# A change to a kernel

A Trainium2 kernel in raw Bass. Each change is traced through the code before it is run; then its result is given, and at the end why.

## The inputs

From the reference program:

~~~python
kernel_name = 'mk_gnn_resnorm_d2_gnn_r8_4d85a6'
~~~

The reference program's inputs, by name, type and shape:

~~~text
x: float32 [6250, 128]
src: int32 [200000]
dst: int32 [200000]
L0_gnn_W: float32 [128, 128]
L0_gnn_att: float32 [1, 4, 64]
L1_gnn_linA_w: float32 [3, 128, 256]
L1_gnn_linA_b: float32 [3, 128]
L1_gnn_linB_w: float32 [3, 1, 128]
L1_gnn_linB_b: float32 [3, 1]
L1_gnn_lin_w: float32 [3, 128, 256]
L1_gnn_lin_b: float32 [3, 128]
L1_gnn_gamma: float32 [2, 128]
L1_gnn_beta: float32 [2, 128]
L1_gnn_final_w: float32 [128, 128]
L1_gnn_final_b: float32 [128]
~~~

## The kernel

This version passes the check below. Parts that the changes do not touch are left out, as marked.

~~~python
from contextlib import ExitStack, contextmanager
import numpy as np
import concourse.bass as bass
from concourse import mybir
F32 = mybir.dt.float32
I32 = mybir.dt.int32
BF16 = mybir.dt.bfloat16
ALU = mybir.AluOpType
ACT = mybir.ActivationFunctionType
P = 128
T = 4
GE = P * T
W = 32
S = 3
H = 4
U = 8
# ... lines 17 to 24 left out
C_ID, C_A2, C_A1, C_LH, C_LP, C_B, C_AB = (P * n for n in range(7))
C_BB, C_LB, C_GA, C_BE = (P * 7 + n for n in range(4))
PW = P * 7 + 4
# ... lines 28 to 36 left out
def reached(k0, off, n, done=None):
    if done is not None and not done["ahead"]:
# ... lines 39 to 41 left out
    def step(turn, off, new=True):
# ... lines 43 to 46 left out
        for off in range(per):
            step(turn, off)
    with eng.Fori(2, turns) as turn:
        for off in range(per):
            step(turn, off)
    for off in range(max(lag for lag, stage in order)):
        step(turns, off, new=False)
# ... lines 54 to 56 left out
def gnn_kernel(nc, x, src, dst, W0, att, linA_w, linA_b, linB_w, linB_b, lin_w, lin_b, gamma, beta, final_w, final_b,
               out):
    N, D = x.shape
# ... lines 60 to 63 left out
    QP = -(-E // (GE * CQ))
    NG = QP * CQ
    assert NG % U == 0 and QP <= P and L * 4 * D + D <= U * T * 2 * D - N // NB * D
    QW = GE * CQ
# ... lines 68 to 75 left out
    IW = N // W + 2
    MAXW = (L + 1) * NG * (N // W)
    PADDST = 16 * N
    NONE16 = 255.0
    T0 = nc.dram_tensor("gat_rows", (N, TW), F32, kind="Internal").ap()
    SI = nc.dram_tensor("gat_si", (NA * H, 1), F32, kind="Internal").ap()
    T1 = nc.dram_tensor("mp_rows", (N, TW), F32, kind="Internal").ap()
    A3 = nc.dram_tensor("mp_dst_rows", (NA, S * D), BF16, kind="Internal").ap()
    REL = nc.dram_tensor("rel_dst", (NG, GE), F32, kind="Internal").ap()
    REL16 = nc.dram_tensor("rel_dst16", (NG, GE), BF16, kind="Internal").ap()
    MORE = nc.dram_tensor("more_windows", (1, NG), I32, kind="Internal").ap()
    BASE = nc.dram_tensor("window_base", (1, NG), I32, kind="Internal").ap()
    with ExitStack() as ctx:
        def sb(name, shape, dt=F32):
            return ctx.enter_context(nc.sbuf_tensor(name, shape, dt))
        def sem(name):
            return ctx.enter_context(nc.semaphore(name))
        PS = [ctx.enter_context(nc.psum_tensor(f"ps{n}", [P, 512], F32)) for n in range(8)]
        xT = sb("xT", [P, N])
        mh = sb("mh", [P, NA])
        acc = sb("acc", [P, 2, AC])
        hT = mh[:, 0:N]
        dstI = acc[0:QP, 0, 0:QW].bitcast(I32)
        srcI = acc[0:QP, 0, QW:2 * QW].bitcast(I32)
        dstF = acc[0:QP, 1, 0:QW]
        srcF = acc[0:QP, 1, QW:2 * QW]
        relF = mh[0:QP, 0:QW]
        rel16 = acc[0:QP, 0, 2 * QW:3 * QW].bitcast(BF16)[:, 0:QW]
        idx_all = sb("idx_all", [P, (NG + LOOKAHEAD) * T], I32)
        rel_all = sb("rel_all", [P, NG * T])
        idx = sb("idx", [P, U * T], I32)
        per_group = sb("per_group", [P, NG], I32)
        base_sb = per_group[0:1, :]
        more = per_group[32:33, :]
        first = per_group[64:65, :]
        windows = sb("windows", [1, L + 1], I32)
        shift = sb("shift", [P, 1])
        xrel = sb("xrel", [P, T])
        xidx = sb("xidx", [P, T], I32)
        baseF = sb("baseF", [P, CQ])
        baseI = sb("baseI", [P, CQ], I32)
        moreF = sb("moreF", [P, CQ])
        moreI = sb("moreI", [P, 2, CQ], I32)
        G = sb("G", [P, U, T * TW])
        Grows = G[:, :, :].rearrange("p u (t c) -> p u t c", t=T)
        ring = sb("ring", [P, 8, GE])
        relbc = ring[:, 0, :]
        relbc16 = ring[:, 0:4, :].bitcast(BF16)[:, :, 0:GE]
        selT = ring[:, 4:8, :]
        pen = sb("pen", [P, 2, GE])
        sel = sb("sel", [P, U, T * W])
        selw = sb("selw", [P, 4, T * W])
        selT16 = selT.bitcast(BF16)[:, :, 0:GE]
        awin = sb("awin", [S * W, 4, D], BF16)
        junk = sb("junk", [P, GE])
        weighted = sb("weighted", [P, 4, T * D])
        R = weighted[:, 0:2, :]
        ex = weighted[:, 2:4, :]
        mx = sb("mx", [P, 4, 2])
        sm = sb("sm", [P, 4, S, 2])
        sm16 = sb("sm16", [P, 4, S - 1, 2], BF16)
        rhs16 = sb("rhs16", [P, 2, S, 2 * H], BF16)
        dg = sb("dg", [P, 2, S, W], BF16)
        e8 = sb("e8", [P, 2, T, 2 * H])
        den4 = sb("den4", [H, 2, W])
        al = sb("al", [P, 2, 4, T * H])
        mnew = sb("mnew", [P, 2, W])
        dd = sb("dd", [P, 4, 2 * W])
# ... lines 144 to 150 stand in the diff
        tbl = room(0, TW)
        xblk = room(BU * TW, D)
        atile = room(BL * TW, D)
        hblk = room(BL * TW + BU * D, NB)
        rows_all = acc[:, :, :].rearrange("p s n -> p (s n)")
        a3_all = acc[:, :, :].bitcast(BF16).rearrange("p s n -> p (s n)")
        si_all = weighted[:, :, :].rearrange("p a b -> p (a b)")[:, 0:NT * BU * H]
        yblk = atile[:, :, 0:NB]
        gblk = ring[:, 5:8, :].rearrange("p a b -> p (a b)")[:,
            0:BU * 2 * NB].rearrange("p (u s n) -> p u s n", u=BU, s=2)
        xrows = room(0, D)
        x1rows = room(BU * D, D)
        grows = R[:, :, :].rearrange("p a c -> p (a c)")[:, 0:BU * D].rearrange("p (u c) -> p u c", u=BU)
        dens = sb("dens", [P, BU, 2, H])
        stats = sb("stats", [P, N // CH, 6])
        mv = sb("mv", [P, 4])
        bst = sb("bst", [P, BU, 6])
        bmv = sb("bmv", [P, BU, 2])
        bsd = sb("bsd", [P, BU, 1])
        bnm = sb("bnm", [P, BU, 1])
        brs = sb("brs", [P, BU, 1])
        params = sb("params", [P, L, PW])
        cur = sb("cur", [P, PW])
        wraw = G[:, :, :].rearrange("p u c -> p (u c)")[:, 0:L * 4 * D].rearrange("p (l c) -> p l c", l=L)
        fwraw = G[:, :, :].rearrange("p u c -> p (u c)")[:, L * 4 * D:L * 4 * D + D]
        xall = G[:, :, :].rearrange("p u c -> p (u c)")[:, U * T * TW - NT * BU * D:U * T * TW] \
            .rearrange("p (b c) -> p b c", c=D)
        fwT = sb("fwT", [P, D])
        fbcol = sb("fbcol", [P, 1])
        dsel = sb("dsel", [P, H])
        WT = sb("WT", [P, D])
        rhs0 = sb("rhs0", [P, D + 2 * H])
        acol = sb("acol", [P, 2])
        ablk = sb("ablk", [P, 2 * H])
        ident = sb("ident", [P, P])
        iotaI = junk[:, 0:IW].bitcast(I32)
        iotaF = sb("iotaF", [P, IW])
        pI = sb("pI", [P, 6], I32)
        pF = sb("pF", [P, 6])
        blkI = junk[:, 2 * P:3 * P].bitcast(I32)
        blkF = junk[:, 3 * P:4 * P]
        headrep = sb("headrep", [P, P], BF16)
        rep4 = sb("rep4", [H, P])
        dh = sb("dh", [P, H])
        dn = sb("dn", [P, W])
        dhc = sb("dhc", [P, H])
        epsc = sb("epsc", [P, 1])
        negbig = sb("negbig", [P, 1])
        bn = sb("bn", [P, 2])
        zeros = sb("zeros", [W, H])
        zeros16 = sb("zeros16", [W, S * D], BF16)
        pads_filled = sem("pads_filled")
        edges_loaded = sem("edges_loaded")
        weights_loaded = sem("weights_loaded")
        iotas_made = sem("iotas_made")
        prep = sem("prep")
        weightsT_ps = sem("weightsT_ps")
        weightsT_kept = sem("weightsT_kept")
        wa_ps = sem("wa_ps")
        edgesT_ps = sem("edgesT_ps")
        rel_stored = sem("rel_stored")
        rel16_stored = sem("rel16_stored")
        base_stored = sem("base_stored")
        base_loaded = sem("base_loaded")
        more_stored = sem("more_stored")
        more_loaded = sem("more_loaded")
# ... lines 217 to 220 left out
        x_blk = sem("x_blk")
        xT_ps = sem("xT_ps")
        xT_saved = sem("xT_saved")
        xT_blk = sem("xT_blk")
        t0_ps = sem("t0_ps")
        tbl_made = sem("tbl_made")
        tbl_out = [sem(f"tbl_out{n}") for n in range(BU)]
        a_out = [sem(f"a_out{n}") for n in range(2)]
        si_out = sem("si_out")
        idx_ready = sem("idx_ready")
        waited = sem("waited")
        gathered = [sem(f"gathered{n}") for n in range(U)]
        win_in = [sem(f"win_in{n}") for n in range(4)]
        gat_sems = {name: sem(f"gat_{name}") for name in (
                    "selT sel pen sjT mx dg mxs ma hi r1 mid r2 e8s den den4 rhs e8 mnew dd mkept ex "
                    "ee R nd tt acc").split()}
        gat_sems["al"] = [sem(f"gat_al{n}") for n in range(4)]
        mp_sems = {name: sem(f"mp_{name}") for name in (
                    "selT sel hk hidden part logit gate selw agg acc").split()}
        gat = dict(ahead=True, rows=lambda k, off: (gathered[off % U], 8 * k + 64 * (off // U + 1)),
                              window=lambda k, off: (win_in[off % 4], 8 * k + 32 * (off // 4 + 1)), **gat_sems)
        mp = dict(ahead=True, rows=lambda k, off: (gathered[off % U], 8 * k + (8 * NG + 64 * (off // U + 1))),
                             window=lambda k, off: (win_in[off % 4], 8 * k + (8 * NG + 32 * (off // 4 + 1))), **mp_sems)
        x_total = sem("x_total")
        x_counted = sem("x_counted")
        x_scan = sem("x_scan")
        x_idx = sem("x_idx")
        x_rows = sem("x_rows")
        x_win = sem("x_win")
        x_shift = sem("x_shift")
        x_rel = sem("x_rel")
        x_free = sem("x_free")
        def one_by_one(sems, w):
            return dict(ahead=False, rows=lambda k, off: (x_rows, w * 64 + 64),
                                   window=lambda k, off: (x_win, w * 32 + 32), **sems)
        ln_blk = sem("ln_blk")
        ln_numT = sem("ln_numT")
        ln_den = sem("ln_den")
        ln_rden = sem("ln_rden")
        ln_gat = sem("ln_gat")
        ln_y = sem("ln_y")
        ln_st = sem("ln_st")
        ln_mv = sem("ln_mv")
        ln_sd = sem("ln_sd")
        ln_rs = sem("ln_rs")
        ln_rows = sem("ln_rows")
        ln_x1T = sem("ln_x1T")
        ln_x1 = sem("ln_x1")
        ln_h = sem("ln_h")
        l_cur = sem("l_cur")
        l_blk = sem("l_blk")
        l_kept = sem("l_kept")
        l_ablk = sem("l_ablk")
        l_a_ps = sem("l_a_ps")
        l_ahi = sem("l_ahi")
        l_arem = sem("l_arem")
        l_amid = sem("l_amid")
        l_alo = sem("l_alo")
        l_tab_ps = sem("l_tab_ps")
        l_rows = sem("l_rows")
        l_hrows = sem("l_hrows")
        l_emb_ps = sem("l_emb_ps")
        l_emb = sem("l_emb")
        l_stats = sem("l_stats")
        l_bn = sem("l_bn")
# ... lines 286 to 291 stand in the diff
        f_st = sem("f_st")
        f_mv = sem("f_mv")
        f_sd = sem("f_sd")
        f_rs = sem("f_rs")
        f_nm = sem("f_nm")
        f_out = sem("f_out")
        out_done = [sem(f"out_done{n}") for n in range(BU)]
        def nodes(turn, off, per=BU):
            return bass.ds(turn * (per * NB) + off * NB, NB)
        def spare(off):
            return BU + off % BU % (8 - BU)
        def spare_since(off):
            return next(n for n in range(1, BU + 1) if spare(off - n) == spare(off))
        def row(turn, off, width, lo, n=D):
            return bass.ds(turn * (BL * width) + (off * width + lo), n)
        def chunk(turn, off):
            return bass.ds(turn * (BU * CH) + off * CH, CH)
        block = ctx.enter_context(nc.Block())
        def windows_before(eng, q):
            eng.wait_ge(x_total, L + 1)
            return eng.value_load(windows[0:1, bass.ds(q, 1)], min_val=0, max_val=MAXW)
        @contextmanager
        def extra_windows(eng, q):
            before = windows_before(eng, q)
            total = windows_before(eng, 1)
            with eng.If(total > 0):
                eng.wait_ge(x_counted, 1)
                eng.sem_inc(waited, 1)
                with eng.Fori(0, NG) as g:
                    count = eng.value_load(more[0:1, bass.ds(g, 1)], min_val=0, max_val=N // W)
                    earlier = eng.value_load(first[0:1, bass.ds(g, 1)], min_val=0, max_val=MAXW)
                    base = eng.value_load(base_sb[0:1, bass.ds(g, 1)], min_val=0, max_val=N - 1)
                    with eng.If(count > 0):
                        with eng.Fori(0, count) as k:
                            yield Window(g=g, node=(base + k * W + W).with_bounds(min_val=W, max_val=N - 1),
                                                  n=earlier + k, w=before + earlier + k, q=q, k=k)
                eng.wait_ge(x_free, before + total + (q + 1))
                eng.sem_inc(waited, 1)
        @block.sync
        def _(sp):
            sp.wait_ge(pads_filled, 2)
            for tile, lst in ((dstI, dst), (srcI, src)):
                sp.dma_start(tile[0:QF, :], lst[0:QF * QW].rearrange("(q e) -> q e", e=QW)).then_inc(edges_loaded, 16)
                sp.dma_start(tile[QF:QF + 1, 0:E - QF * QW],
                             lst[QF * QW:E].rearrange("(q e) -> q e", q=1)).then_inc(edges_loaded, 16)
            def col(ap):
                return ap.rearrange("(p o) -> p o", o=1)
            with nc.allow_non_contiguous_dma(reason="columns of small weights"):
                sp.dma_start(rhs0[:, 0:D], W0).then_inc(weights_loaded, 16)
                for h in range(H):
                    for ij, lo in ((0, C), (1, 0)):
                        sp.dma_start(acol[C * h:C * h + C, ij:ij + 1],
                                     col(att[0, h, lo:lo + C])).then_inc(weights_loaded, 16)
                sp.dma_start(wraw[:, :, 0:2 * D], linA_w.rearrange("l k c -> k l c")).then_inc(weights_loaded, 16)
                sp.dma_start(wraw[:, :, 2 * D:4 * D], lin_w.rearrange("l k c -> k l c")).then_inc(weights_loaded, 16)
                sp.dma_start(fwraw, final_w).then_inc(weights_loaded, 16)
                sp.dma_start(fbcol[:, :], col(final_b)).then_inc(weights_loaded, 16)
                sp.dma_start(params[:, :, C_B:C_B + D],
                             linB_w.rearrange("l o k -> (o l) k").partition_broadcast(P)).then_inc(weights_loaded, 16)
                sp.dma_start(params[:, :, C_AB:C_AB + D], linA_b.partition_broadcast(P)).then_inc(weights_loaded, 16)
                sp.dma_start(params[:, :, C_BB:C_BB + 1], linB_b.partition_broadcast(P)).then_inc(weights_loaded, 16)
                for l in range(L):
                    sp.dma_start(params[:, l, C_LB:C_LB + 1], col(lin_b[l, :])).then_inc(weights_loaded, 16)
                    if l < L - 1:
                        sp.dma_start(params[:, l, C_GA:C_GA + 1], col(gamma[l, :])).then_inc(weights_loaded, 16)
# ... lines 357 to 367 left out
            with sp.Fori(0, NT) as it:
                for u in range(BU):
                    sp.wait_ge(tbl_made, it * (3 * BU) + (3 * u + 3))
                    sp.dma_start(T0[bass.ds(it * (NB * BU) + u * NB, NB), :],
                                 tbl[0:NB, u, 0:TW]).then_inc(tbl_out[u], 16)
                sp.dma_start(SI[bass.ds(it * (NB * BU * H), NB * BU * H), :]
                             .rearrange("(b n h) o -> n b (h o)", h=H, n=NB),
                             si_all[0:NB, bass.ds(it * (BU * H), BU * H)]
# ... lines 376 to 385 left out
            def gat_window(k0, off):
                base = sp.value_load(base_sb[0:1, bass.ds(k0 + off, 1)], min_val=0, max_val=N - 1)
                if reached(k0, off, 4):
                    sp.wait_ge(gat["rhs"], k0 + (off - 3))
                sp.dma_start(relbc16[:, off % 4, :], REL16[bass.ds(k0 + off, 1), :].rearrange("o e -> (o e)")
                             .partition_broadcast(P)).then_inc(win_in[off % 4], 16)
                sp.dma_start(sm[:, off % 4, 0, 0:1], SI[bass.ds(base * H, W * H), :]).then_inc(win_in[off % 4], 16)
# ... lines 393 to 398 left out
            with extra_windows(sp, 0) as at:
                sp.wait_ge(x_free, at.w + (at.q + 1))
                sp.sem_inc(waited, 1)
                sp.dma_start(relbc, REL[bass.ds(at.g, 1), :].rearrange("o e -> (o e)")
                             .partition_broadcast(P)).then_inc(x_win, 16)
                sp.dma_start(sm[:, 0, 0, 0:1], SI[bass.ds(at.node * H, W * H), :]).then_inc(x_win, 16)
# ... lines 405 to 412 left out
            with sp.Fori(0, L) as l:
                kl = l * NG
                km = kl + windows_before(sp, l)
                with sp.Fori(0, NT // 2) as it:
                    for half in range(2):
                        sp.wait_ge(l_rows, l * (NT * BU) + it * BL + (half * BU + BU))
                        sp.wait_ge(l_hrows, l * (NT * BU) + it * BL + (half * BU + BU))
                        sp.dma_start(T1[bass.ds(it * (NB * BL) + half * NB * BU, NB * BU), :]
# ... lines 421 to 423 left out
                with sp.Fori(0, NT // 2) as it:
                    for half in range(2):
                        sp.wait_ge(l_alo, l * (NT * BU) + it * BL + (half * BU + BU))
                        sp.dma_start(A3[bass.ds(it * (NB * BL) + half * NB * BU, NB * BU), :]
                                     .rearrange("(b n) c -> n b c", n=NB),
                                     a3_all[0:NB, row(it, half * BU, S * D, 0, BU * S * D)]
                                     .rearrange("n (b c) -> n b c", c=S * D)).then_inc(a_out[half], 16)
# ... lines 431 to 433 left out
                def window(k0, off):
                    base = sp.value_load(base_sb[0:1, bass.ds(k0 + off, 1)], min_val=0, max_val=N - 1)
                    if reached(k0, off, 4):
                        sp.wait_ge(mp["hk"], km + k0 + (off - 3))
                    sp.dma_start(relbc16[0:S * W, off % 4, :], REL16[bass.ds(k0 + off, 1), :].rearrange("o e -> (o e)")
                                 .partition_broadcast(S * W)).then_inc(win_in[off % 4], 16)
                    sp.dma_start(awin[:, off % 4, :],
                                 A3[bass.ds(base, W), :].rearrange("n (s d) -> (n s) d",
                                     s=S)).then_inc(win_in[off % 4], 16)
# ... lines 443 to 448 left out
                with extra_windows(sp, l + 1) as at:
                    sp.wait_ge(x_free, at.w + (at.q + 1))
                    sp.sem_inc(waited, 1)
                    sp.dma_start(relbc[0:S * W, :], REL[bass.ds(at.g, 1), :].rearrange("o e -> (o e)")
                                 .partition_broadcast(S * W)).then_inc(x_win, 16)
                    sp.dma_start(awin[:, 0, :],
                                 A3[bass.ds(at.node, W), :].rearrange("n (s d) -> (n s) d", s=S)).then_inc(x_win, 16)
            with sp.Fori(0, NT) as it:
                for u in range(BU):
                    sp.wait_ge(f_out, it * BU + (u + 1))
                    sp.dma_start(out[bass.ds(it * (NB * BU) + u * NB, NB), :],
# ... lines 460 to 463 left out
        def _(pool):
# ... lines 465 to 471 left out
            def gather(table, width, k0, off, before, freed):
# ... lines 473 to 477 left out
                for t in range(T):
                    pool.indirect_dma_start(
                        out=G[:, u, width * t:width * (t + 1)], out_offset=None, in_=table,
                        in_offset=bass.IndirectOffsetOnAxis(ap=idx[:, T * u + t:T * u + t + 1], axis=0),
                    ).then_inc(gathered[u], 16)
            def gather_extra(table, at):
                pool.wait_ge(x_idx, at.w + 1)
                pool.sem_inc(waited, 1)
                for t in range(T):
                    pool.indirect_dma_start(
                        out=G[:, 0, TW * t:TW * (t + 1)], out_offset=None, in_=table,
                        in_offset=bass.IndirectOffsetOnAxis(ap=xidx[:, t:t + 1], axis=0)).then_inc(x_rows, 16)
# ... lines 490 to 520 left out
        def _(act):
# ... lines 522 to 538 left out
            def copy_idx(k0, off):
                nc.scalar.copy(idx[:, T * (off % U):T * (off % U) + T],
                               idx_all[:, bass.ds(k0 * T + off * T, T)]).then_inc(idx_ready, 1)
# ... lines 542 to 544 left out
            def gat_pen(k0, off, done=gat):
                if reached(k0, off, 2, done):
                    act.wait_ge(done["mx"], k0 + (off - 1))
                act.wait_ge(done["selT"], k0 + (off + 1))
                nc.scalar.activation(pen[:, off % 2, :], selT16[:, off % 4, :], ACT.Identity, bias=negbig[:, 0:1],
# ... lines 550 to 555 left out
            def gat_exp(k0, off, done=gat):
# ... lines 557 to 562 left out
                nc.scalar.activation(ex[:, off % 2, :].rearrange("p (s c) -> p s c", c=C),
                                     al[:, off % 2, 3, :].unsqueeze(2).to_broadcast([P, T * H, C]),
# ... lines 565 to 585 left out
            def copy_idx_extra(at):
                act.wait_ge(x_free, at.w + (at.q + 1))
                nc.scalar.copy(xidx[:, :], idx_all[:, bass.ds(at.g * T, T)]).then_inc(x_idx, 1)
# ... lines 589 to 611 left out
            with act.Fori(0, L) as l:
# ... lines 613 to 630 left out
                def a_high(turn, off):
                    act.wait_ge(l_a_ps, turn * BL + lb + (off + 1))
                    nc.scalar.copy(a3_all[0:NB, row(turn, off, S * D, 0)], PS[off % BU][0:NB, 0:D]).then_inc(l_ahi, 1)
                def a_middle(turn, off):
                    act.wait_ge(l_arem, turn * BL + lb + (off + 1))
                    nc.scalar.copy(a3_all[0:NB, row(turn, off, S * D, D)], atile[0:NB, off % BU, :]).then_inc(l_amid, 1)
# ... lines 637 to 640 left out
                def gate_of(k0, off, done=mp):
                    act.wait_ge(done["logit"], km + k0 + (off + 1))
                    nc.scalar.activation(gate[:, off % 4, :], logit[:, off % 4, :], ACT.Sigmoid,
                                         bias=cur[:, C_BB:C_BB + 1]).then_inc(done["gate"], 1)
# ... lines 645 to 659 left out
                def relu(turn, off):
                    act.wait_ge(l_emb_ps, turn * BU + l * (CT * BU) + (off + 1))
                    nc.scalar.activation(hT[:, chunk(turn, off)], PS[off % BU][:, 0:CH], ACT.Relu,
                                         bias=cur[:, C_LB:C_LB + 1]).then_inc(l_emb, 1)
# ... lines 664 to 682 left out
        def _(dve):
# ... lines 684 to 692 left out
            then(v.tensor_copy(iotaF[:, :], iotaI))
# ... lines 694 to 696 left out
            then(v.tensor_single_scalar(pI[:, 4:5], pI[:, 0:1], 43, ALU.mult))
            then(v.tensor_single_scalar(pI[:, 5:6], pI[:, 4:5], 7, ALU.arith_shift_right))
            then(v.tensor_copy(pF[:, :], pI[:, :]))
            then(v.tensor_single_scalar(blkI, iotaI[:, 0:P], 5, ALU.arith_shift_right))
            then(v.tensor_copy(blkF, blkI))
            then(v.tensor_scalar(ident[:, :], iotaF[:, 0:P], pF[:, 0:1], None, ALU.is_equal))
            assert done[0] == PREP_IDENT
            then(v.tensor_scalar(headrep[:, :], blkF, pF[:, 2:3], None, ALU.is_equal))
            then(v.tensor_scalar(rep4[:, :], blkF[0:H, :], pF[0:H, 0:1], None, ALU.is_equal))
            then(v.tensor_scalar(dh[:, :], iotaF[:, 0:H], pF[:, 2:3], None, ALU.is_equal))
            then(v.tensor_scalar(dn[:, :], iotaF[:, 0:W], pF[:, 1:2], None, ALU.is_equal))
            then(v.tensor_scalar(dhc[:, :], iotaF[:, 0:H], pF[:, 3:4], None, ALU.is_equal))
            then(v.tensor_scalar(dsel[:, :], iotaF[:, 0:H], float(C), pF[:, 0:1], ALU.mult, ALU.is_equal))
# ... lines 710 to 723 left out
            then(v.tensor_tensor(relF.rearrange("q (c e) -> q c e", c=CQ), dst_g,
                                 baseF[0:QP, :].unsqueeze(2).to_broadcast([QP, CQ, GE]), ALU.subtract))
# ... lines 726 to 731 left out
            for n, dest in enumerate((rel_all, idx_all)):
# ... lines 733 to 739 left out
            then(v.tensor_scalar(ablk[:, 0:H], dhc[:, :], acol[:, 0:1], None, ALU.mult))
            then(v.tensor_scalar(ablk[:, H:2 * H], dhc[:, :], acol[:, 1:2], None, ALU.mult))
# ... lines 742 to 750 left out
            then(v.scalar_tensor_tensor(dstF, relF, float(N), relF, ALU.is_lt, ALU.mult))
# ... lines 752 to 755 left out
            def table_x(turn, off):
# ... lines 757 to 759 left out
                v.tensor_single_scalar(xblk[0:NB, u, :].unsqueeze(1), xall[0:NB, bass.ds(n + off, 1), :], 0.0,
                                       ALU.add).then_inc(x_blk, 1)
            def table_rows(turn, off):
# ... lines 763 to 767 left out
                v.tensor_single_scalar(tbl[0:NB, u, D:2 * D].rearrange("n (w h) -> n w h", h=H),
                                       PS[u][0:NB, P + D:P + D + H].unsqueeze(1).to_broadcast([NB, W, H]), 0.0,
                                       ALU.add).then_inc(tbl_made, 1)
                v.tensor_single_scalar(si_all[0:NB, bass.ds(n * H + off * H, H)], PS[u][0:NB,
# ... lines 772 to 781 left out
            for q in range(L + 1):
                v.tensor_single_scalar(windows[0:1, q:q + 1], shift[32:33, :], float(q), ALU.mult).then_inc(x_total, 1)
            base, held = {}, {}
            base_regs = [dve.alloc_register(f"base{n}") for n in range(2 * U)]
            def load_bases(k0, lo, hi):
                regs = base_regs[0:hi - lo]
                dve.load(regs, base_sb[0:1, bass.ds(k0 + lo, hi - lo)])
                for n, reg in enumerate(regs):
                    base[lo + n] = dve.snap(reg, min_val=0, max_val=N - 1)
            iotaW = iotaF[:, 0:W].unsqueeze(1).to_broadcast([P, T, W])
            def make_sel(k0, off, made):
                rel4 = rel_all[:, bass.ds(k0 * T + off * T, T)].unsqueeze(2).to_broadcast([P, T, W])
                v.tensor_tensor(sel[:, off % U, :].rearrange("p (t n) -> p t n", t=T), iotaW, rel4,
                                ALU.is_equal).then_inc(made, 1)
            def make_selT(k0, off, tile, rows, node, made):
                v.tensor_scalar(tile[0:rows, off % 4, :], relbc16[0:rows, off % 4, :], node, None,
                                ALU.is_equal).then_inc(made, 1)
            def gat_selT(k0, off, done=gat):
# ... lines 800 to 803 left out
                make_selT(k0, off, selT16, P, pF[:, 1:2], done["selT"])
            def gat_sel(k0, off, done=gat):
                if reached(k0, off, U, done):
                    dve.wait_ge(done["nd"], k0 + (off - U + 1))
                make_sel(k0, off, done["sel"])
# ... lines 809 to 823 left out
            def gat_ma(k0, off, done=gat):
                m = mx[:, off % 4, :]
                dve.wait_ge(done["mxs"], k0 + (off + 1))
                v.scalar_tensor_tensor(sm[:, off % 4, 0, 1:2], m[:, 1:2], SLOPE, m[:, 1:2], ALU.mult,
# ... lines 828 to 842 left out
            def gat_rhs(k0, off, done=gat):
# ... lines 844 to 847 left out
                v.tensor_tensor(rhs16[:, off % 2, :, :].rearrange("p s (a h) -> p s a h", h=H),
                                dh[:, :].unsqueeze(1).unsqueeze(1).to_broadcast([P, S, 2, H]),
                                m.unsqueeze(3).to_broadcast([P, S, 2, H]), ALU.mult).then_inc(done["rhs"], 1)
                v.tensor_tensor(dg[:, off % 2, :, :], dn[:, :].unsqueeze(1).to_broadcast([P, S, W]),
                                m[:, :, 1:2].to_broadcast([P, S, W]), ALU.mult).then_inc(done["dg"], 1)
            def gat_e8s(k0, off, done=gat):
# ... lines 854 to 856 left out
                v.tensor_reduce(e8[:, off % 2, :, :],
                                PS[2 + off % 2][:, 0:T * S * 2 * H].rearrange("p (t s c) -> p t c s", t=T, s=S),
# ... lines 859 to 868 left out
            def gat_al1(k0, off, done=gat):
                a = al[:, off % 2, :, :]
                dve.wait_ge(done["al"][0], k0 + (off + 1))
                v.scalar_tensor_tensor(a[:, 1, :], a[:, 0, :], SLOPE, a[:, 0, :], ALU.mult,
# ... lines 873 to 881 left out
            def gat_mnew(k0, off, done=gat):
                held["mrun"] = mh[:, bass.ds(base[off], W)]
# ... lines 884 to 899 left out
            def gat_R(k0, off, done=gat):
# ... lines 901 to 903 left out
                v.tensor_tensor(R[:, off % 2, :].rearrange("p (t c) -> p t c", t=T), Grows[:, off % U, :, 0:D],
                                ex[:, off % 2, :].rearrange("p (t c) -> p t c", t=T), ALU.mult).then_inc(done["R"], 1)
            def gat_tt(k0, off, done=gat):
                held["run"] = acc[:, :, bass.ds(base[off], W)]
# ... lines 908 to 914 left out
                v.tensor_tensor(t2[:, 1, :, :], nd, e[:, 1:2, :].to_broadcast([P, 2, W]),
                    ALU.mult).then_inc(done["tt"], 1)
                v.tensor_tensor(t2[:, 0, :, :], held["run"], e[:, 0:1, :].to_broadcast([P, 2, W]),
                                ALU.mult).then_inc(done["tt"], 1)
# ... lines 919 to 944 left out
            def make_extra_sel(at, tile, rows, node, selT_done, sel_done, window):
                v.tensor_single_scalar(shift[:, :], iotaF[:, bass.ds(at.k + 1, 1)], float(W),
                    ALU.mult).then_inc(x_shift, 1)
                dve.wait_ge(x_shift, at.w + 1)
                v.tensor_scalar(xrel[:, :], rel_all[:, bass.ds(at.g * T, T)], shift[:, 0:1], None,
                                ALU.subtract).then_inc(x_rel, 1)
                dve.wait_ge(*window)
                v.tensor_scalar(tile[0:rows, 0, :].rearrange("n (t p) -> n p t", t=T),
                                relbc[0:rows, :].rearrange("n (p t) -> n p t", t=T),
                                shift[0:rows, 0:1], node, ALU.subtract, ALU.is_equal).then_inc(selT_done, 1)
                dve.wait_ge(x_rel, at.w + 1)
                v.tensor_tensor(sel[:, 0, :].rearrange("p (t n) -> p t n", t=T), iotaW,
                                xrel[:, :].unsqueeze(2).to_broadcast([P, T, W]), ALU.is_equal).then_inc(sel_done, 1)
# ... lines 958 to 964 left out
            with dve.If(total > 0):
                one, sums = R[32:33, 0, 0:NG], (junk[32:33, 0:NG], pen[32:33, 0, 0:NG])
                added(v.tensor_copy(one, more))
# ... lines 968 to 973 left out
                added(v.tensor_tensor(sums[1 - n], sums[n], one, ALU.subtract))
# ... lines 975 to 977 left out
            with extra_windows(dve, 0) as at:
# ... lines 979 to 981 left out
                make_extra_sel(at, selT16, P, pF[:, 1:2], now["selT"], now["sel"], now["window"](0, 0))
# ... lines 983 to 1001 left out
            def ln_divide(turn, off):
# ... lines 1003 to 1006 left out
                v.tensor_tensor(grows[0:NB, u, :].rearrange("n (h c) -> n h c", h=H),
                                PS[u][0:NB, 0:D].rearrange("n (h c) -> n h c", h=H),
                                dens[0:NB, u, 1, :].unsqueeze(2).to_broadcast([NB, H, C]), ALU.mult).then_inc(ln_gat, 1)
# ... lines 1010 to 1018 left out
                if reached(n, off, BU):
                    dve.wait_ge(ln_rows, n + (off - BU + 1))
                dve.sem_inc(waited, 1)
                v.bn_aggr(bmv[0:NB, u, :], bst[0:NB, u, :]).then_inc(ln_mv, 1)
            def ln_deviation(turn, off):
                n, u = turn * BL, off % BU
                dve.wait_ge(ln_sd, n + (off + 1))
                if reached(n, off, BU):
                    dve.wait_ge(ln_rows, n + (off - BU + 1))
                v.reciprocal(brs[0:NB, u, :], bsd[0:NB, u, :]).then_inc(ln_rs, 1)
            def ln_scale(turn, off):
                n, u = turn * BL, off % BU
                dve.wait_ge(ln_rs, n + (off + 1))
                if reached(n, off, BU):
                    dve.wait_ge(ln_x1T, n + (off - BU + 1))
                v.tensor_scalar(x1rows[0:NB, u, :], grows[0:NB, u, :], bmv[0:NB, u, 0:1], brs[0:NB, u, :],
                                ALU.subtract, ALU.mult).then_inc(ln_rows, 1)
            node_steps(dve, NT // 2, ((8, ln_deviation), (6, ln_stats), (9, ln_scale), (2, ln_dens), (7, ln_mean_var),
                                      (3, ln_recip), (4, ln_divide)), BL)
            dve.wait_ge(ln_x1, NT * BU)
            dve.wait_ge(ln_h, NT * BU)
            dve.sem_inc(l_bn, 1)
            with dve.Fori(0, L) as l:
                kl = l * NG
                km = kl + windows_before(dve, l)
                dve.wait_ge(l_bn, l * 4 + 1)
                v.tensor_copy(cur[:, :], params[:, bass.ds(l, 1), :].rearrange("p o c -> p (o c)")).then_inc(l_cur, 1)
                dve.wait_ge(l_cur, l + 1)
                dve.sem_inc(waited, 1)
                lb = l * (NT * BU)
                def normed(turn, off):
                    n = turn * BL + lb
                    if reached(turn * BL, off, BU):
                        dve.wait_ge(l_tab_ps, n + (off - BU + 1))
                        dve.wait_ge(l_kept, n + (off - BU + 1))
                    v.tensor_scalar(hblk[:, off % BU, :], hT[:, nodes(turn, off, BL)], bn[:, 0:1], bn[:, 1:2], ALU.mult,
                                    ALU.add).then_inc(l_blk, 1)
                def c_rows(turn, off):
                    n = turn * BL + lb
                    dve.wait_ge(l_tab_ps, n + (off + 1))
                    v.tensor_tensor(rows_all[0:NB, row(turn, off, TW, D)], PS[spare(off)][0:NB, 0:D],
                                    cur[0:NB, C_AB:C_AB + D], ALU.add).then_inc(l_rows, 1)
                node_steps(dve, NT // 2, ((3, c_rows), (0, normed)), BL)
                def again(turn, off):
                    n = turn * BL + lb
                    if reached(turn * BL, off, BU):
                        dve.wait_ge(l_a_ps, n + (off - BU + 1))
                    v.tensor_single_scalar(hblk[:, off % BU, :], hT[:, nodes(turn, off, BL)], 0.0,
                                           ALU.add).then_inc(l_ablk, 1)
                def a_rest(turn, off):
                    n, u = turn * BL + lb, off % BU
                    if reached(turn * BL, off, BU):
                        dve.wait_ge(l_alo, n + (off - BU + 1))
                    dve.wait_ge(l_ahi, n + (off + 1))
                    v.tensor_tensor(atile[0:NB, u, :], PS[u][0:NB, 0:D], a3_all[0:NB, row(turn, off, S * D, 0)],
                                    ALU.subtract).then_inc(l_arem, 1)
                def a_low(turn, off):
                    dve.wait_ge(l_amid, turn * BL + lb + (off + 1))
                    v.tensor_tensor(a3_all[0:NB, row(turn, off, S * D, 2 * D)], atile[0:NB, off % BU, :],
                                    a3_all[0:NB, row(turn, off, S * D, D)], ALU.subtract).then_inc(l_alo, 1)
                dve.wait_ge(l_tab_ps, lb + NT * BU)
                dve.wait_ge(l_kept, lb + NT * BU)
                dve.sem_inc(waited, 1)
                node_steps(dve, NT // 2, ((5, a_low), (0, again), (3, a_rest)), BL)
                for half in range(2):
# ... lines 1084 to 1096 stand in the diff
                        dve.wait_ge(done["logit"], km + k0 + (off - 1))
                    dve.wait_ge(done["hk"], km + k0 + (off + 1))
                    v.tensor_tensor(pen[:, off % 2, :].rearrange("p (t c) -> p t c", t=T),
                                    PS[off % 2][:, :].rearrange("p (t c) -> p t c", t=T),
                                    Grows[:, off % U, :, D:2 * D], ALU.add).then_inc(done["hidden"], 1)
                def mp_logit(k0, off, done=mp):
                    if reached(k0, off, 1, done):
                        dve.wait_ge(done["logit"], km + k0 + off)
                    if reached(k0, off, 4, done):
                        dve.wait_ge(done["gate"], km + k0 + (off - 3))
# ... lines 1107 to 1119 stand in the diff
                    run = acc[:, 0, bass.ds(base[off], W)]
                    dve.wait_ge(done["agg"], km + k0 + (off + 1))
                    if reached(k0, off, 1, done):
                        dve.wait_ge(done["acc"], km + k0 + off)
                    v.tensor_tensor(run, run, PS[2 + off % 2][:, 0:W], ALU.add).then_inc(done["acc"], 1)
                mp_order = ((1, mp_hidden), (4, mp_E), (0, mp_selT), (1, mp_logit), (2, mp_C), (0, mp_sel))
                def step(k0, off, new=True):
                    for lag, stage in mp_order:
                        if reached(k0, off, lag) and (new or off < lag):
# ... lines 1129 to 1134 stand in the diff
                    k0 = turn * U
                    load_bases(k0, -U, U)
                    for off in range(U):
                        step(k0, off)
                load_bases(NG, -U, 0)
                for off in range(4):
                    step(NG, off, new=False)
                dve.wait_ge(mp["acc"], km + NG)
                dve.sem_inc(x_free, 1)
                with extra_windows(dve, l + 1) as at:
                    now, k0 = one_by_one(mp_sems, at.w), NG + at.n
                    dve.wait_ge(x_free, at.w + (at.q + 1))
                    base[0] = at.node
                    make_extra_sel(at, selT16, S * W, pF[0:S * W, 5:6], now["selT"], now["sel"], now["window"](0, 0))
                    for stage in (mp_hidden, mp_logit, mp_C, mp_E):
                        stage(k0, 0, now)
                    dve.wait_ge(now["acc"], km + k0 + 1)
                    dve.sem_inc(x_free, 1)
                def emb_stats(turn, off):
                    dve.wait_ge(l_emb, turn * BU + l * (CT * BU) + (off + 1))
                    v.bn_stats(stats[:, bass.ds(turn * BU + off, 1), :].rearrange("p o s -> p (o s)"),
                               hT[:, chunk(turn, off)]).then_inc(l_stats, 1)
                node_steps(dve, CT, ((2, emb_stats),))
                dve.wait_ge(l_stats, l * (CT * BU) + CT * BU)
                dve.sem_inc(waited, 1)
                v.bn_aggr(mv[:, 0:2], stats[:, :, :].rearrange("p n s -> p (n s)")).then_inc(l_bn, 1)
                dve.wait_ge(l_sd, l + 1)
                v.reciprocal(mv[:, 3:4], mv[:, 2:3]).then_inc(l_bn, 1)
                dve.wait_ge(l_bn, l * 4 + 3)
                v.tensor_tensor(bn[:, 0:1], mv[:, 3:4], cur[:, C_GA:C_GA + 1], ALU.mult).then_inc(l_bn, 1)
                dve.wait_ge(l_bn, l * 4 + 4)
                v.tensor_tensor(mv[:, 2:3], mv[:, 0:1], bn[:, 0:1], ALU.mult).then_inc(l_ms, 1)
                dve.wait_ge(l_ms, l + 1)
                v.tensor_tensor(bn[:, 1:2], cur[:, C_BE:C_BE + 1], mv[:, 2:3], ALU.subtract).then_inc(l_bn, 1)
            def f_residual(turn, off):
                n, u = turn * BL, off % BU
                if reached(n, off, BU):
                    dve.wait_ge(f_yT, n + (off - BU + 1))
                dve.wait_ge(f_lin, n + (off + 1))
                v.scalar_tensor_tensor(yblk[:, u, :], PS[spare(off)][:, 0:NB], fbcol[:, 0:1], xT[:, nodes(turn,
                    off, BL)], ALU.add,
                                       ALU.add).then_inc(f_y, 1)
            def f_stats(turn, off):
                u = off % BU
                dve.wait_ge(f_yT, turn * BL + (off + 1))
                v.bn_stats(bst[0:NB, u, :], PS[u][0:NB, 0:D]).then_inc(f_st, 1)
            def f_mean_var(turn, off):
                u = off % BU
                dve.wait_ge(f_st, turn * BL + (off + 1))
                dve.sem_inc(waited, 1)
                v.bn_aggr(bmv[0:NB, u, :], bst[0:NB, u, :]).then_inc(f_mv, 1)
            def f_deviation(turn, off):
                n, u = turn * BL, off % BU
                if reached(n, off, BU):
                    dve.wait_ge(f_out, n + (off - BU + 1))
                dve.wait_ge(f_sd, n + (off + 1))
                v.reciprocal(brs[0:NB, u, :], bsd[0:NB, u, :]).then_inc(f_rs, 1)
            def f_shift(turn, off):
                u = off % BU
                dve.wait_ge(f_rs, turn * BL + (off + 1))
                v.scalar_tensor_tensor(bnm[0:NB, u, :], bmv[0:NB, u, 0:1], -1.0, brs[0:NB, u, :], ALU.mult,
                                       ALU.mult).then_inc(f_nm, 1)
            node_steps(dve, NT // 2, ((6, f_shift), (1, f_residual), (3, f_stats), (5, f_deviation), (4,
                f_mean_var)), BL)
        @block.tensor
        def _(pe):
# ... lines 1201 to 1209 left out
            for n, lst in enumerate((relF, srcF)):
                pe.wait_ge(prep, (PREP_REL, PREP_SRC)[n])
                for t in range(T):
                    if n:
                        pe.wait_ge(prep, PREP_SRC + t + 1)
                    for c in range(CQ):
                        i = tr(PS[4 + t][:, P * c:P * c + QP],
                               lst[:, GE * c:GE * c + GE].rearrange("q (p t) -> q p t", t=T)[:, :, t],
# ... lines 1218 to 1241 left out
            def gat_e8(k0, off, done=gat):
# ... lines 1243 to 1246 left out
                pe.wait_ge(done["selT"], k0 + (off + 1))
                pe.wait_ge(done["rhs"], k0 + (off + 1))
                for t in range(T):
                    mm(PS[2 + b][:, S * 2 * H * t:S * 2 * H * t + S * 2 * H], selT16[:, off % 4, P * t:P * t + P],
                       rhs16[:, b, :, :].rearrange("p s c -> p (s c)"), start=True, stop=True)
                pe.wait_ge(done["dg"], k0 + (off + 1))
                for s in range(S):
                    i = mm(PS[2 + b][:, P:P + W], headrep[:, :], dg[:, b, s, :], start=(s == 0), stop=(s == S - 1))
                i.then_inc(done["e8"], 1)
            def gat_den(k0, off, done=gat):
# ... lines 1257 to 1259 left out
                pe.wait_ge(done["sel"], k0 + (off + 1))
                pe.wait_ge(done["ex"], k0 + (off + 1))
                for t in range(T):
                    i = mm(PS[6 + b][0:H, 0:W], ex[:, b, D * t:D * t + D:C], sel[:, off % U, W * t:W * t + W],
                           start=(t == 0), stop=(t == T - 1))
                i.then_inc(done["den"], 1)
            def gat_nd(k0, off, done=gat):
# ... lines 1267 to 1272 left out
                for t in range(T):
                    i = mm(PS[4 + b][:, 0:W], R[:, b, D * t:D * t + D], sel[:, off % U, W * t:W * t + W],
# ... lines 1275 to 1309 left out
            with pe.Fori(0, L) as l:
# ... lines 1311 to 1315 left out
                def table(turn, off):
# ... lines 1317 to 1323 left out
                    mm(PS[spare(off)][0:NB, 0:D], hblk[:, u, :], cur[:, C_A2:C_A2 + D], start=True, stop=True)
                    tr(PS[u][0:NB, 0:D], hblk[:, u, :], ident[:, :]).then_inc(l_tab_ps, 1)
                node_steps(pe, NT // 2, ((1, table),), BL)
                def table_a(turn, off):
# ... lines 1328 to 1331 left out
                    mm(PS[u][0:NB, 0:D], hblk[:, u, :], cur[:, C_A1:C_A1 + D], start=True,
# ... lines 1333 to 1336 left out
                def mp_hk(k0, off, done=mp):
# ... lines 1338 to 1340 left out
                    pe.wait_ge(done["selT"], km + k0 + (off + 1))
                    for t in range(T):
                        i = mm(PS[off % 2][:, D * t:D * t + D], selT16[0:S * W, off % 4, P * t:P * t + P],
# ... lines 1344 to 1371 left out
                def emb(turn, off):
# ... lines 1373 to 1375 left out
                    mm(PS[off % BU][:, 0:CH], cur[:, C_LH:C_LH + D], hT[:, c], start=True, stop=False)
                    mm(PS[off % BU][:, 0:CH], cur[:, C_LP:C_LP + D], acc[:, 0, c], start=False,
# ... lines 1378 to 1410 left out
~~~

## The check

Each version is built for the chip and then run in the instruction-level simulator with its race detector on. The run must end, and the outputs must be finite and agree with the reference within bounds. A version can fail by a data race, a semaphore race, a deadlock, NaN or inf, wrong values, a read of memory that it has not written, or a refusal by the build. The simulator fills memory that was never written with NaN and refuses most reads of bytes that still belong to an earlier tile. The race detector takes semaphore waits and drains, with what follows from them, as order. Queue order serves between TensorE's matmuls and transposes, except in the row-tile case below; on another engine it does not order a compute instruction's write after an earlier compute instruction's read, whatever the distance. It also counts as data races, when nothing orders them, two engines on one PSUM bank and 32-partition quadrant, reads included; two matmuls from different row tiles of one tiling mode into one bank and quadrant; and two Pool instructions in which different Q7 cores both read or both write the same 16 partitions, the cores being counted from each operand's start partition. A wait on an engine's compute instruction covers its earlier compute instructions. Most reads of SBUF or PSUM bytes last written under another tensor's name are refused, padding included.

## Change 1, to the kernel above

~~~diff
--- before.py
+++ after.py
@@ -144,7 +144,11 @@
         ee = sb("ee", [P, 4, 2 * W])
         tt = sb("tt", [P, 2, 2, 2 * W])
         logit = sb("logit", [P, 4, T])
+        wP = PS[6][:, 0:D]
         gate = sb("gate", [P, 4, T])
+        selP = PS[7][:, :].rearrange("p (b c) -> p b c", b=4)
+        iotaP = PS[6][:, 2 * D:2 * D + W]
+        nodeP = PS[6][:, 3 * D:3 * D + 1]
         flat = ring[:, :, :].rearrange("p a b -> p (a b)")
         def room(lo, width):
             return flat[:, lo:lo + BU * width].rearrange("p (u c) -> p u c", u=BU)
@@ -286,6 +290,7 @@
         l_ms = sem("l_ms")
         l_sd = sem("l_sd")
         l_clear = sem("l_clear")
+        l_consts = sem("l_consts")
         f_lin = sem("f_lin")
         f_y = sem("f_y")
         f_yT = sem("f_yT")
@@ -1084,13 +1089,20 @@
                     dve.wait_ge(a_out[half], l * (8 * NT) + 8 * NT)
                 dve.sem_inc(waited, 1)
                 v.memset(acc[:, 0, 0:NA], 0.0).then_inc(l_clear, 1)
+                v.tensor_copy(wP, cur[:, C_B:C_B + D]).then_inc(l_consts, 1)
+                v.tensor_copy(iotaP, iotaF[:, 0:W]).then_inc(l_consts, 1)
+                v.tensor_copy(nodeP, pF[:, 5:6]).then_inc(l_consts, 1)
                 def mp_selT(k0, off, done=mp):
                     if reached(k0, off, 4, done):
                         dve.wait_ge(done["hk"], km + k0 + (off - 3))
                     dve.wait_ge(*done["window"](kl + k0, off))
-                    make_selT(k0, off, selT16, S * W, pF[0:S * W, 5:6], done["selT"])
+                    v.tensor_tensor(selT16[0:S * W, off % 4, :], relbc16[0:S * W, off % 4, :],
+                                    nodeP[0:S * W, :].to_broadcast([S * W, GE]), ALU.is_equal).then_inc(done["selT"], 1)
                 def mp_sel(k0, off, done=mp):
-                    make_sel(k0, off, done["sel"])
+                    rel4 = rel_all[:, bass.ds(k0 * T + off * T, T)].unsqueeze(2).to_broadcast([P, T, W])
+                    v.tensor_tensor(selP[:, off % 4, :].rearrange("p (t n) -> p t n", t=T),
+                                    iotaP.unsqueeze(1).to_broadcast([P, T, W]), rel4,
+                                    ALU.is_equal).then_inc(done["sel"], 1)
                 def mp_hidden(k0, off, done=mp):
                     dve.wait_ge(*done["rows"](kl + k0, off))
                     if reached(k0, off, 2, done):
@@ -1107,13 +1119,14 @@
                     dve.wait_ge(done["hidden"], km + k0 + (off + 1))
                     for t in range(T):
                         v.scalar_tensor_tensor(junk[:, P * t:P * t + P], pen[:, off % 2, P * t:P * t + P], 0.0,
-                                               cur[:, C_B:C_B + D], ALU.max, ALU.mult,
+                                               wP, ALU.max, ALU.mult,
                                                accum_out=logit[:, off % 4, t:t + 1]).then_inc(
                                                    done["logit"] if t == T - 1 else done["part"], 1)
                 def mp_C(k0, off, done=mp):
                     dve.wait_ge(done["gate"], km + k0 + (off + 1))
+                    one = selP[:, off % 4, :] if done["ahead"] else sel[:, 0, :]
                     v.tensor_tensor(selw[:, off % 4, :].rearrange("p (t n) -> p t n", t=T),
-                                    sel[:, off % U, :].rearrange("p (t n) -> p t n", t=T),
+                                    one.rearrange("p (t n) -> p t n", t=T),
                                     gate[:, off % 4, :].unsqueeze(2).to_broadcast([P, T, W]),
                                     ALU.mult).then_inc(done["selw"], 1)
                 def mp_E(k0, off, done=mp):
@@ -1129,6 +1142,7 @@
                             stage(k0, off - lag)
                 load_bases(0, 0, U)
                 dve.wait_ge(l_clear, l + 1)
+                dve.wait_ge(l_consts, 3 * l + 3)
                 for off in range(U):
                     step(0, off)
                 with dve.Fori(1, NG // U) as turn:
~~~

### Trace

1. Hunks in order.
   - Names: `wP` = PS[6] columns 0:D, `iotaP` = PS[6] 2D:2D+W, `nodeP` = PS[6] column 3D, `selP` = PS[7] as four slots.
   - A new semaphore, `l_consts`.
   - Three `tensor_copy` calls fill `wP`, `iotaP` and `nodeP` in each layer. `mp_selT` becomes a `tensor_tensor` against `nodeP`. `mp_sel` writes `selP[:, off % 4, :]` instead of `sel[:, off % U, :]`, reading `iotaP`.
   - `mp_logit` reads `wP` in place of `cur`.
   - `mp_C` reads `selP` when `done["ahead"]` is true, else `sel[:, 0, :]`.
   - A wait `l_consts >= 3 * l + 3` is added before the first steps.

2. Shapes. `hT` and `ident` place D = 128 features on the partitions. In PS[6], `wP` is bytes 0 to 511, `iotaP` bytes 1024 to 1151 and `nodeP` bytes 1536 to 1539; none overlap and all stay inside 2 KiB. PS[7] holds 4 x 128 fp32 = 512 columns, and T * W = 128 fits each slot. No SBUF is added.

3. Are the operands legal? The Trainium skill's PSUM page says a VectorE instruction takes at most one tensor input from PSUM and writes 4-byte dtypes there.
   - `mp_selT`: relbc16 in SBUF, `nodeP` in PSUM, output bf16 in SBUF.
   - `mp_sel`: `iotaP` in PSUM, `rel4` in SBUF, output fp32 in PSUM.
   - `mp_logit`: `pen` in SBUF, `wP` in PSUM, and 0.0 an immediate.
   - `mp_C`: `selP` in PSUM, `gate` in SBUF, output in SBUF.
   - The copies read SBUF and write fp32.
   Each has one PSUM tensor input. `mp_hidden` and `mp_E` already read one bank each and gain nothing. All operands start at partition 0. `nodeP[0:S * W, :].to_broadcast([S * W, GE])` stretches one column to 512 with step 0, matching relbc16's [96, 512].

4. Who writes the constants before the first read? Layer 0: the copies raise `l_consts` to 3, and the wait is 3 * 0 + 3 = 3. Layer 1: 6 against 6. Only these copies raise it and only DVE waits on it, so no other increment can meet the wait. The wait stands before `step(0, 0)`, whose `mp_selT` and `mp_sel` are the first readers. `cur` was awaited by `dve.wait_ge(l_cur, l + 1)`; `pF` and `iotaF` come from the preparation.

5. Does anything still use PS[6] or PS[7] when the copies and the first `mp_sel` write them? PE's `table` writes `PS[spare(off)]`, and `spare` returns BU and above, up to bank 7. DVE waits `l_tab_ps >= lb + NT * BU`, so all those writes are done. `table_a` writes `PS[u]` with u < BU. The definition of `gblk` bounds BU: it needs BU * 2 * NB columns out of 3 * 512 = 1536; with NB = 128 this gives BU at most 6, so u is at most 5.

6. The earlier reader of these banks is DVE's own `c_rows`, and DVE queue order does not cover write after read. Is there a wait? `c_rows` raises `l_rows`; SP waits for the full `l_rows` count in its first loop, then issues the A3 stores that raise `a_out[half]`; DVE waits `a_out[half] >= l * (8 * NT) + 8 * NT` for both halves before the copies. For each half, NT // 2 stores of 16 make 8 * NT, so the wait needs every store. That closes the chain through SP. ACT's printed reads in this phase are `PS[off % BU]`, and the `a_out` chain includes `l_alo`, which follows them.

7. Banks during message passing. PE writes `PS[off % 2]` in `mp_hk`, and `mp_E` reads `PS[2 + off % 2]` after `agg`. Printed lines put nothing of PE or ACT on banks 6 and 7 in this phase. The body of the aggregation stage is left out; its output is fixed by `mp_E`'s read.

8. Read after write on `selP`. `mp_order` runs hidden(1), E(4), selT(0), logit(1), C(2), sel(0). For window 0, `mp_sel` is issued in step 0, `mp_logit` in step 1, `mp_C` in step 2. `mp_C` waits `gate >= km + 1`; ACT's `gate_of` waits `logit >= km + 1`; that logit instruction follows `mp_sel(0)` on DVE, and a wait on a compute instruction covers its engine's earlier compute instructions. So the one-hot has landed.

9. Write after read with the ring cut from eight slots to four: is step 4's `mp_sel` ordered after `mp_C(0)`? Both use slot 0. `mp_C(0)` ran in step 2. In step 4, before `mp_sel(4)`, lag 4 runs `mp_E(0)`, which waits `agg >= km + 1`. The aggregation consumes `selw`, whose producer is `mp_C(0)`; PE's wait line itself is left out, but that matmul cannot be ordered after the `selw` write, as the passing kernel requires for its data, without such a wait. So `mp_C(0)` is complete. A middle trip, turn 1 with off = 0 (window 8): `mp_E(k0, -4)` waits `agg` for window 4, which shares slot 0, before `mp_sel(8)`. The order E before sel in the tuple is what makes four slots enough.

10. Last trip. `step(NG, off, new=False)` runs `mp_C` for off 0 and 1, with offsets -2 and -1, giving slots 2 and 3. NG is a multiple of U = 8, so windows NG - 2 and NG - 1 were written to slots 6 % 4 = 2 and 7 % 4 = 3. They agree.

11. Extra windows. `one_by_one` sets ahead=False, so `mp_C` reads `sel[:, 0, :]`, which `make_extra_sel` writes there. `mp_logit` still reads `wP`, which nothing in this phase overwrites. `gate` again follows `logit`, which follows the selection on DVE.

12. `mp_selT` keeps its `hk` and window waits and its single increment of `selT`; `mp_sel` keeps one increment of `sel`. Counts for the other engines are unchanged.

13. Next layer: may PE's `table` overwrite PS[6] while DVE reads `wP`? `hblk` is made by `normed` and signalled by `l_blk`, issued after all of the earlier layer's DVE work; the matmul on `hblk` depends on it, though its wait is left out. After the last layer, the final product needs `hT` from `relu`, which follows `emb`, which reads the finished `acc`; DVE's last update of `acc` comes after its reads of `wP`. PE's waits there are left out, but the data needs them. The rewrite of `wP` in layer 1 is again behind `l_tab_ps` and `a_out`, as in steps 5 and 6.

14. Values. The copies are fp32 to fp32; the same comparisons and products are made, so the results are unchanged.

15. No fault was found. The riskiest access is `mp_sel` into a four-slot ring in PS[7], closed by `dve.wait_ge(done["agg"], km + k0 + (off + 1))` in `mp_E`, which runs earlier in the same step. Next is the first write to PS[6] after `c_rows`, closed by the `a_out` waits. The forecast is a pass; the remaining doubt is in the left-out PE lines.

Verdict before the run: it passes the check (chance of passing: 86 in 100).

### Result

The version passed the check. It also gave the right result on a Trainium2 chip.

## Why change 1 passed

A near version failed with a data race:

~~~text
PsumBankConflict: PSUM bank conflict (core 0): Activation WRITE(ps6) and the earlier DVE READ(ps6) both use PSUM bank 6, partitions 0-31, and nothing orders them: the earlier instruction is DVE instruction #10675 and engine Activation is only synchronized with DVE instructions through #10672.
Prior Instruction I-8051 : DVE TensorTensor wait:S[win_in2]>=R[DVE_tmp_8023] out=[dt.bfloat16@ring_set+6144:[[8192, 96], [1, 512]]] in=[dt.bfloat16@ring_set+2048:[[8192, 96], [1, 512]], dt.float32@ps6_set+384:[[512, 96], [0, 512]]] op=AluOpType.is_equal  update:S[mp_selT]++1
[cut]
~~~

From that version to this one:

~~~diff
--- before.py
+++ after.py
@@ -146,5 +146,6 @@
         logit = sb("logit", [P, 4, T])
         wP = PS[6][:, 0:D]
-        gate = PS[6][:, D:D + 4 * T].rearrange("p (b t) -> p b t", b=4)
+        gate = sb("gate", [P, 4, T])
+        selP = PS[7][:, :].rearrange("p (b c) -> p b c", b=4)
         iotaP = PS[6][:, 2 * D:2 * D + W]
         nodeP = PS[6][:, 3 * D:3 * D + 1]
@@ -1100,5 +1101,5 @@
                 def mp_sel(k0, off, done=mp):
                     rel4 = rel_all[:, bass.ds(k0 * T + off * T, T)].unsqueeze(2).to_broadcast([P, T, W])
-                    v.tensor_tensor(sel[:, off % U, :].rearrange("p (t n) -> p t n", t=T),
+                    v.tensor_tensor(selP[:, off % 4, :].rearrange("p (t n) -> p t n", t=T),
                                     iotaP.unsqueeze(1).to_broadcast([P, T, W]), rel4,
                                     ALU.is_equal).then_inc(done["sel"], 1)
@@ -1124,6 +1125,7 @@
                 def mp_C(k0, off, done=mp):
                     dve.wait_ge(done["gate"], km + k0 + (off + 1))
+                    one = selP[:, off % 4, :] if done["ahead"] else sel[:, 0, :]
                     v.tensor_tensor(selw[:, off % 4, :].rearrange("p (t n) -> p t n", t=T),
-                                    sel[:, off % U, :].rearrange("p (t n) -> p t n", t=T),
+                                    one.rearrange("p (t n) -> p t n", t=T),
                                     gate[:, off % 4, :].unsqueeze(2).to_broadcast([P, T, W]),
                                     ALU.mult).then_inc(done["selw"], 1)
~~~

The likeliest break is bank sharing. While messages are passed, DVE reads `wP`, `iotaP` and `nodeP` from PS[6] in almost every step, and no wait holds ACT away from those reads. What keeps it right is `gate = sb("gate", [P, 4, T])`: `gate_of` writes SBUF, so the printed code leaves PS[6] to DVE in this phase. `selP` in PS[7] is likewise written and read by DVE alone.

The near version had `gate = PS[6][:, D:D + 4 * T]`. Its message reports an Activation write of ps6, likely `gate_of`, against a DVE read at `ps6_set+384`, which is `nodeP` (3 * 128). The wait on `win_in2` and output offset 6144 fit slot 2 of `mp_selT`. ACT waits only for `logit`. After the last logit instruction of window 0, DVE issues `mp_sel` of 1, `mp_hidden` of 1, then `mp_selT` of 2: three later, matching #10672 and #10675 (likely that pair). Disjoint columns do not help.

The rule is one engine per bank and 32-partition quadrant unless ordered. The check and message state it, and the Trainium skill's PSUM page agrees, measuring such collisions on trn2. The near version on a chip: not run. Moving the selection to PS[7] was not needed against this fault.

The trace in hindsight. Step 7 decided it, though it did not name `gate`, the ACT output beside the new constants. Steps 4 and 6 close the first fill correctly: 3 and 6 for `l_consts`, NT // 2 stores of 16 giving 8 * NT.

Step 9 is false in "The order E before sel in the tuple is what makes four slots enough", and step 15 names only that `agg` wait; it does close the access, but it is not what the four slots need. In step 4, `mp_logit` of window 3 waits for `logit` of window 2, issued in step 3 after `mp_C(0)` of step 2. That DVE wait covers `mp_C(0)` before `mp_sel(4)`, with no `mp_E`.

Step 3's "Each has one PSUM tensor input" does not hold for the three copies, which have none; the limit of at most one is still met. Steps 9 and 13 leaned on left-out PE waits, and step 5 guessed NB = 128. The pass settles the doubt about PE lines for the simulator's check.

To carry over. When constants that one engine keeps reading are moved into a PSUM bank, check that no other engine's output shares that bank and quadrant without a wait, even in disjoint columns.
